# A change to a kernel

A Trainium2 kernel in Tile for eight cores. Each change is traced through the code before it is run; then its result is given, and at the end why.

## The inputs

From the reference program:

~~~python
kernel_name = 'mk_seq_postln_d1_jaxref_r4_20a0b9'
_drawn_inputs = setup_float32
def setup_float32(seed: int=0):
    np.random.seed(seed)
    _w = jnp.asarray
    def _L0_attn_setup():
        import jax, jax.numpy as jnp
        import numpy as np
        HIDDEN = 512
        KEY = 512
        EPS = 1e-05
        key = jax.random.key(0)
        k1, k2, k3 = jax.random.split(key, 3)
        B, S = (4, 512)
        x = jax.random.normal(k1, (B, S, HIDDEN), dtype=jnp.float32)
        bq = 1.0 / np.sqrt(HIDDEN)
        qkv = jax.random.uniform(k2, (HIDDEN, KEY * 3), minval=-bq, maxval=bq, dtype=jnp.float32)
        bo = 1.0 / np.sqrt(KEY)
        o_proj = jax.random.uniform(k3, (KEY, HIDDEN), minval=-bo, maxval=bo, dtype=jnp.float32)
        gamma = jnp.ones((HIDDEN,), dtype=jnp.float32)
        beta = jnp.zeros((HIDDEN,), dtype=jnp.float32)
        return {'x': x, 'qkv': qkv, 'o_proj': o_proj, 'gamma': gamma, 'beta': beta}
    _L0_attn_in = _L0_attn_setup()
    def _L0_ffn_setup():
        import jax, jax.numpy as jnp
        import numpy as np
        TOP_K = 2
        key = jax.random.key(0)
        ks = jax.random.split(key, 5)
        B, S, D, INTER, E = (4, 512, 512, 512, 8)
        x = jax.random.normal(ks[0], (B, S, D), dtype=jnp.float32)
        w1 = jax.random.normal(ks[1], (INTER, D), dtype=jnp.float32) * (1.0 / np.sqrt(D))
        w3 = jax.random.normal(ks[2], (INTER, INTER), dtype=jnp.float32) * (1.0 / np.sqrt(INTER))
        w2 = jax.random.normal(ks[3], (D, INTER), dtype=jnp.float32) * (1.0 / np.sqrt(INTER))
        wr = jax.random.normal(ks[4], (E, D), dtype=jnp.float32) * (1.0 / np.sqrt(D))
        return {'x': x, 'w1': w1, 'w3': w3, 'w2': w2, 'wr': wr}
    _L0_ffn_in = _L0_ffn_setup()
    _d = {'L0_attn_x': _L0_attn_in['x'], 'L0_attn_qkv': _L0_attn_in['qkv'], 'L0_attn_o_proj': _L0_attn_in['o_proj'], 'L0_attn_gamma': _L0_attn_in['gamma'], 'L0_attn_beta': _L0_attn_in['beta'], 'L0_ffn_w1': _L0_ffn_in['w1'], 'L0_ffn_w3': _L0_ffn_in['w3'], 'L0_ffn_w2': _L0_ffn_in['w2'], 'L0_ffn_wr': _L0_ffn_in['wr']}
    _x0 = _d['L0_attn_x']
    _d['L0_attn_x'] = jax.random.normal(jax.random.fold_in(jax.random.key(0), 1), (4, 2048, 512), dtype=_x0.dtype)
    del _x0
    return _d
def setup_float32(seed=0):
    import zlib
    import numpy as np
    out = dict(_drawn_inputs(seed))
    spreads = {'L0_attn_gamma': (1.0, 0.6), 'L0_attn_beta': (0.0, 0.504)}
    factors = {'L0_attn_qkv': 3.067, 'L0_attn_o_proj': 2.912, 'L0_ffn_w1': 8.0, 'L0_ffn_wr': 8.0}
    for name, (base, spread) in spreads.items():
        noise = np.random.default_rng([zlib.crc32(name.encode()), seed]).standard_normal(out[name].shape)
        drawn = base * np.exp(spread * noise) if base else spread * noise
        out[name] = jnp.asarray(drawn.astype(out[name].dtype))
    for name, factor in factors.items():
        out[name] = (out[name] * factor).astype(out[name].dtype)
    return out
def setup_inputs():
    return {k: jnp.asarray(v).astype(jnp.bfloat16) for k, v in setup_float32(0).items()}
~~~

## The kernel

This version passes the check below.

~~~python
import math
from contextlib import ExitStack
import numpy as np
import concourse.bass as bass
from concourse import masks, mybir
from concourse.libnrt import get_dma_mask_from_physical, logical_to_physical_core_id
F32 = mybir.dt.float32
BF16 = mybir.dt.bfloat16
ACT = mybir.ActivationFunctionType
ALU = mybir.AluOpType
AX = mybir.AxisListType
ENG = mybir.EngineType
P = 128
NS = 8
EPS = 1e-5
NEG = -1e30
CHIP = [list(range(8))]
def input_shard_spec():
    blk = ("hbm", ("core_a", "core_b"))
    return {
        "L0_attn_x": (("core_a", "core_b"), None, None),
        "L0_attn_o_proj": (None, "hbm"),
        "L0_ffn_w1": blk,
        "L0_ffn_w3": blk,
        "L0_ffn_w2": blk,
    }
def _mask_table():
    t = np.zeros((2, P, 2 * P), np.float32)
    s = np.arange(P)
    t[:, :, :P] = np.where(s[None, :] <= s[:, None], 0.0, NEG)
    t[0, :, P:] = NEG
    return t
def kernel(tc, ins, outs):
    nc = tc.nc
    out = outs[0]
    x = ins["L0_attn_x"]
    qkv, wo = ins["L0_attn_qkv"], ins["L0_attn_o_proj"]
    gam, bet = ins["L0_attn_gamma"], ins["L0_attn_beta"]
    w1, w3, w2, wr = (ins["L0_ffn_" + n] for n in ("w1", "w3", "w2", "wr"))
    isq = 1.0 / math.sqrt(512.0)
    table = nc.inline_tensor(_mask_table(), name="mask_table")
    par_sp = nc.sync.partition_id() % 2
    pid_pool = nc.gpsimd.partition_id()
    with ExitStack() as st:
        const = st.enter_context(tc.sbuf_pool(name="const", bufs=1))
        wk = st.enter_context(tc.sbuf_pool(name="wk", bufs=2))
        sm = st.enter_context(tc.sbuf_pool(name="sm", bufs=4))
        dr = st.enter_context(tc.tile_pool(name="dr", bufs=1, space=bass.MemoryType.DRAM))
        ps_s = st.enter_context(tc.psum_pool(name="ps_s", bufs=4))
        ps_t = st.enter_context(tc.psum_pool(name="ps_t", bufs=2))
        ps_m = st.enter_context(tc.psum_pool(name="ps_m", bufs=2))
        ident = const.tile([P, P], BF16, name="ident")
        masks.make_identity(nc, ident[:])
        nhalf = const.tile([P, 4], F32, name="nhalf")
        nc.gpsimd.memset(nhalf[:], -0.5)
        wqk = const.tile([P, 4, 1024], BF16, name="wqk")
        qv = qkv.rearrange("(b p) n -> p b n", p=P)
        xs = const.tile([P, 16, 512], BF16, name="xs")
        xr = x[0].rearrange("(j two q) f -> two q j f", two=2, q=P)
        xd = xs[:].rearrange("p (j two) f -> p two j f", two=2)
        def xload(w, j0, n):
            sel = par_sp if w == 0 else 1 - par_sp
            nc.sync.dma_start(xd[:, w, j0:j0 + n, :],
                              xr[bass.ds(sel, 1), :, j0:j0 + n, :].rearrange("o q j f -> q (o j) f"))
        nc.scalar.dma_start(wqk[:, :, 0:512], qv[:, :, 0:512])
        xload(0, 0, 2)
        xload(1, 0, 2)
        nc.scalar.dma_start(wqk[:, :, 512:1024], qv[:, :, 512:1024])
        g4 = const.tile([P, 4], BF16, name="g4")
        b4 = const.tile([P, 4], BF16, name="b4")
        nc.scalar.dma_start(g4[:], gam.rearrange("(b p) -> p b", p=P))
        nc.scalar.dma_start(b4[:], bet.rearrange("(b p) -> p b", p=P))
        xload(0, 2, 2)
        xload(1, 2, 2)
        wvn = const.tile([P, 512], BF16, name="wvn")
        nc.gpsimd.dma_start(wvn[:], qkv.rearrange("(b p) n -> b p n", p=P)[bass.ds(pid_pool // 2, 1), :, 1024:1536]
                            .rearrange("o p n -> p (o n)"))
        won = const.tile([P, 4, 256], BF16, name="won")
        nc.scalar.dma_start(won[:], wo.rearrange("(b p) n -> p b n", p=P))
        wn = const.tile([P, 3, 2, P], BF16, name="wn")
        for k, w in enumerate((w1, w3, w2)):
            nc.scalar.dma_start(wn[:, k], w.rearrange("(b p) n -> p b n", p=P))
        mask = const.tile([P, 2 * P], BF16, name="mask")
        nc.gpsimd.dma_start(mask[:], table[bass.ds(pid_pool % 2, 1)].rearrange("o p f -> p (o f)"))
        xload(0, 4, 2)
        xload(1, 4, 2)
        xload(0, 6, 2)
        xload(1, 6, 2)
        wrs = const.tile([8, 512], BF16, name="wrs")
        nc.scalar.dma_start(wrs[:], wr[:, :])
        iota8 = const.tile([P, 8], F32, name="iota8")
        nc.gpsimd.iota(iota8[:], [[1, 8]], base=0, channel_multiplier=0,
                       allow_small_or_imprecise_dtypes=True)
        frecv = const.tile([P, 8, 32], F32, name="frecv")
        nc.gpsimd.memset(frecv[:], 0.0)
        gf = const.tile([P, 4], F32, name="gf")
        gs = const.tile([P, 4], F32, name="gs")
        wqT = const.tile([P, 4, 512], BF16, name="wqT")
        wkT = const.tile([P, 4, 512], BF16, name="wkT")
        mm = const.tile([P, 4, 512], BF16, name="mm")
        dsb = const.tile([P, 4], BF16, name="dsb")
        csb = const.tile([P, 4], F32, name="csb")
        zs = const.tile([P, 16, 512], BF16, name="zs")
        zT = const.tile([P, 4, 2048], BF16, name="zT")
        yT = const.tile([P, 4, 1024], BF16, name="yT")
        wsh = const.tile([P, 4, 256], BF16, name="wsh")
        wall = const.tile([P, 8, 4, 256], BF16, name="wall")
        wvT = const.tile([P, 4, P], BF16, name="wvT")
        bbc = const.tile([P, 4, P], BF16, name="bbc")
        bo = const.tile([P, 512], F32, name="bo")
        xb = const.tile([P, NS, 512], F32, name="xb")
        x1 = const.tile([P, NS, 512], BF16, name="x1")
        x1T = const.tile([P, 4, NS * P], BF16, name="x1T")
        ot = const.tile([P, NS, 512], BF16, name="ot")
        wrT = const.tile([P, 4, 8], BF16, name="wrT")
        gate = const.tile([P, NS, 8], BF16, name="gate")
        lgs = const.tile([P, NS, 8], F32, name="lgs")
        h1 = const.tile([P, 4, NS * P], BF16, name="h1")
        fs = const.tile([P, 32], F32, name="fs")
        recv = dr.tile([NS, 7, P, 512], BF16, name="recv")
        def wfull(k, b):
            return wall[:, 2 * b:2 * b + 2, k, :]
        def wcols(k, b, c):
            return wall[:, 2 * b + c // 2, k, (c % 2) * P:(c % 2 + 1) * P]
        def transpose512(dst, src):
            for c2 in range(2):
                pt = ps_t.tile([P, 2, 4, P], BF16, name="pt")
                for ci in range(2):
                    for b in range(4):
                        c = 2 * c2 + ci
                        nc.tensor.transpose(pt[:, ci, b, :], src[:, b, c * P:(c + 1) * P], ident[:])
                nc.scalar.copy(dst[:, 2 * c2:2 * c2 + 2, :], pt[:].rearrange("p a b q -> p a (b q)"))
        def fold_qk():
            for i in range(4):
                pm = ps_m.tile([P, 512], F32, name="pm")
                for k in range(4):
                    nc.tensor.matmul(pm[:], lhsT=wqT[:, k, i * P:(i + 1) * P], rhs=wkT[:, k, :],
                                     start=k == 0, stop=k == 3)
                nc.scalar.activation(mm[:, i, :], pm[:], ACT.Identity, scale=gs[:, i:i + 1])
        def fold_c():
            pd = ps_s.tile([P, 4], F32, name="s")
            for k in range(4):
                for i in range(4):
                    nc.tensor.matmul(pd[:, k:k + 1], lhsT=wqk[:, i, k * P:(k + 1) * P], rhs=b4[:, i:i + 1],
                                     start=i == 0, stop=i == 3)
            nc.vector.tensor_scalar(dsb[:], pd[:], isq, None, ALU.mult)
            pc = ps_s.tile([P, 4], F32, name="s")
            for j in range(4):
                for k in range(4):
                    nc.tensor.matmul(pc[:, j:j + 1], lhsT=wkT[:, k, j * P:(j + 1) * P], rhs=dsb[:, k:k + 1],
                                     start=k == 0, stop=k == 3)
            nc.vector.tensor_tensor(csb[:], pc[:], gf[:], ALU.mult)
        def prep_blocks():
            pt = ps_t.tile([P, 4, P], BF16, name="pt")
            for v in range(4):
                nc.tensor.transpose(pt[:, v, :], wvn[:, v * P:(v + 1) * P], ident[:])
            nc.scalar.copy(wvT[:], pt[:])
            pt = ps_t.tile([P, 3, 2, P], BF16, name="pt")
            for k in range(3):
                for b in range(2):
                    nc.tensor.transpose(pt[:, k, b, :], wn[:, k, b, :], ident[:])
            nc.scalar.copy(wsh[:, 1:4, :], pt[:].rearrange("p k b q -> p k (b q)"))
            pw = ps_m.tile([P, 256], F32, name="pm")
            for v in range(4):
                nc.tensor.matmul(pw[:], lhsT=wvT[:, v, :], rhs=won[:, v, :], start=v == 0, stop=v == 3)
            nc.scalar.copy(wsh[:, 0, :], pw[:])
        mvs = {}
        def ln_stats(h):
            mv = sm.tile([P, 4, 2], F32, name="mv")
            rs = sm.tile([P, 4], F32, name="rs")
            for t in range(4):
                stt = sm.tile([P, 6], F32, name="stt")
                nc.vector.bn_stats(stt[:], xs[:, 4 * h + t, :])
                nc.vector.bn_aggr(mv[:, t, :], stt[:])
            nc.gpsimd.tensor_scalar(rs[:], mv[:, :, 1], EPS, None, ALU.add)
            nc.gpsimd.tensor_tensor(rs[:], rs[:], nhalf[:], ALU.pow)
            mvs[h] = (mv, rs)
        def ln_z(h):
            mv, rs = mvs[h]
            for t in range(4):
                nc.vector.tensor_scalar(zs[:, 4 * h + t, :], xs[:, 4 * h + t, :], mv[:, t, 0:1], rs[:, t:t + 1],
                                        ALU.subtract, ALU.mult)
        def z_transpose(j):
            pt = ps_t.tile([P, 4, 2, P], BF16, name="pt")
            for t in range(2):
                for b in range(4):
                    nc.tensor.transpose(pt[:, b, t, :], zs[:, 2 * j + t, b * P:(b + 1) * P], ident[:])
            nc.scalar.copy(zT[:, :, j * 256:(j + 1) * 256], pt[:].rearrange("p b t q -> p b (t q)"))
        def yproj(g):
            for jb in range(4):
                py = ps_m.tile([P, 256], F32, name="pm")
                for i in range(4):
                    rhs = zT[:, i, g * 512:(g + 1) * 512].rearrange("p (j w q) -> p j w q", w=2, q=P)[:, :, 0, :]
                    nc.tensor.matmul(py[:], lhsT=mm[:, i, jb * P:(jb + 1) * P], rhs=rhs, start=i == 0, stop=i == 3)
                nc.scalar.activation(yT[:, jb, g * 256:(g + 1) * 256], py[:], ACT.Identity,
                                     scale=gf[:, jb:jb + 1], bias=csb[:, jb:jb + 1])
        S = {}
        def scores(j):
            nk = (2 * j + 2) * P
            nch = (nk + 511) // 512
            mx = sm.tile([P, 4], F32, name="mx")
            ss = []
            for c in range(nch):
                lo, hi = c * 512, min(nk, c * 512 + 512)
                s = ps_s.tile([P, 512], F32, name="s")
                last = c == nch - 1
                for b in range(4):
                    nc.tensor.matmul(s[:, 0:hi - lo], lhsT=yT[:, b, j * P:(j + 1) * P], rhs=zT[:, b, lo:hi],
                                     start=b == 0, stop=b == 3 and not last)
                if last:
                    nc.tensor.matmul(s[:, hi - lo - 256:hi - lo], lhsT=ident[:], rhs=mask[:],
                                     start=False, stop=True)
                nc.vector.reduce_max(mx[:, c:c + 1], s[:, 0:hi - lo], axis=AX.X)
                ss.append((s, lo, hi))
            S[j] = dict(ss=ss, mx=mx, nch=nch)
        def expo(j):
            d = S[j]
            nch = d["nch"]
            nm = sm.tile([P, 1], F32, name="nm")
            nc.vector.tensor_reduce(nm[:], d["mx"][:, 0:nch], axis=AX.X, op=ALU.max, negate=True)
            pr = wk.tile([P, 2048], BF16, name="pr")
            l4 = sm.tile([P, 4], F32, name="l4")
            for c, (s, lo, hi) in enumerate(d["ss"]):
                nc.scalar.activation(pr[:, lo:hi], s[:, 0:hi - lo], ACT.Exp, bias=nm[:], scale=1.0,
                                     accum_out=l4[:, c:c + 1])
            d.update(pr=pr, l4=l4)
        def ptrans(j):
            d = S[j]
            prT = wk.tile([P, 16, P], BF16, name="prT")
            nt = 2 * j + 2
            for t0 in range(0, nt, 8):
                n = min(8, nt - t0)
                pt = ps_t.tile([P, 8, P], BF16, name="pt")
                for t in range(n):
                    nc.tensor.transpose(pt[:, t, :], d["pr"][:, (t0 + t) * P:(t0 + t + 1) * P], ident[:])
                if t0 == 0:
                    nc.vector.tensor_copy(prT[:, t0:t0 + n, :], pt[:, 0:n, :])
                else:
                    nc.scalar.copy(prT[:, t0:t0 + n, :], pt[:, 0:n, :])
            d["prT"] = prT
        def av(j):
            d = S[j]
            nt = 2 * j + 2
            po = ps_m.tile([P, 4, P], F32, name="pm")
            for b in range(4):
                for t in range(nt):
                    nc.tensor.matmul(po[:, b, :], lhsT=zs[:, t, b * P:(b + 1) * P], rhs=d["prT"][:, t, :],
                                     start=t == 0, stop=t == nt - 1)
            ls = sm.tile([P, 1], F32, name="ls")
            nc.vector.reduce_sum(ls[:], d["l4"][:, 0:d["nch"]], axis=AX.X)
            ri = sm.tile([P, 1], F32, name="ri")
            nc.vector.reciprocal(ri[:], ls[:])
            oT = wk.tile([P, 4, P], BF16, name="oT")
            nc.vector.tensor_tensor(oT[:], po[:], gf[:].unsqueeze(2).to_broadcast([P, 4, P]), ALU.mult)
            d.update(oT=oT, ri=ri)
        def wvo(j):
            d = S[j]
            pu = ps_m.tile([P, 512], F32, name="pm")
            for b in range(4):
                nc.tensor.matmul(pu[:], lhsT=d["oT"][:, b, :], rhs=wfull(0, b), start=b == 0, stop=b == 3)
            u = wk.tile([P, 512], F32, name="u")
            nc.vector.scalar_tensor_tensor(u[:], pu[:], d["ri"][:], xb[:, j, :], ALU.mult, ALU.add)
            stt = sm.tile([P, 6], F32, name="stt")
            mv = sm.tile([P, 2], F32, name="mv2")
            nc.vector.bn_stats(stt[:], u[:])
            nc.vector.bn_aggr(mv[:], stt[:])
            rr = sm.tile([P, 2], F32, name="rr")
            nc.gpsimd.tensor_scalar(rr[:, 0:1], mv[:, 1:2], EPS, None, ALU.add)
            nc.gpsimd.tensor_scalar(rr[:, 1:2], mv[:, 1:2], 1.0 + EPS, EPS * EPS, ALU.mult, ALU.add)
            nc.gpsimd.tensor_tensor(rr[:], rr[:], nhalf[:, 0:2], ALU.pow)
            d.update(u=u, mv=mv, rr=rr)
        def norm(j):
            d = S[j]
            mv, rr, u = d["mv"], d["rr"], d["u"]
            nc.vector.tensor_scalar(x1[:, j, :], u[:], mv[:, 0:1], rr[:, 0:1], ALU.subtract, ALU.mult)
            nb = sm.tile([P, 1], F32, name="nb")
            nc.vector.tensor_scalar(nb[:], mv[:, 0:1], rr[:, 1:2], -1.0, ALU.mult, ALU.mult)
            nc.scalar.activation(ot[:, j, :], u[:], ACT.Identity, scale=rr[:, 1:2], bias=nb[:])
        def x1_transpose(j):
            pt = ps_t.tile([P, 4, P], BF16, name="pt")
            for b in range(4):
                nc.tensor.transpose(pt[:, b, :], x1[:, j, b * P:(b + 1) * P], ident[:])
            nc.vector.tensor_copy(x1T[:, :, j * P:(j + 1) * P], pt[:])
        def logits(j):
            pl = ps_m.tile([P, 8], F32, name="pm")
            for b in range(4):
                nc.tensor.matmul(pl[:], lhsT=x1T[:, b, j * P:(j + 1) * P], rhs=wrT[:, b, :],
                                 start=b == 0, stop=b == 3)
            nc.vector.tensor_copy(lgs[:, j, :], pl[:])
        def gates(g):
            js = slice(4 * g, 4 * g + 4)
            m8 = sm.tile([P, 4, 8], F32, name="m8")
            i8 = sm.tile([P, 4, 8], mybir.dt.uint32, name="i8")
            for t in range(4):
                nc.vector.max(m8[:, t, :], lgs[:, 4 * g + t, :])
                nc.vector.max_index(i8[:, t, :], m8[:, t, :], lgs[:, 4 * g + t, :])
            idf = sm.tile([P, 4, 2], F32, name="idf")
            nc.vector.tensor_copy(idf[:], i8[:, :, 0:2])
            df = sm.tile([P, 4], F32, name="df")
            nc.vector.tensor_tensor(df[:], m8[:, :, 0], m8[:, :, 1], ALU.subtract)
            th = sm.tile([P, 4], F32, name="th")
            nc.scalar.activation(th[:], df[:], ACT.Tanh, scale=0.5)
            gg = sm.tile([P, 4, 2], F32, name="gg")
            nc.vector.tensor_scalar(gg[:, :, 0], th[:], 0.5, 0.5, ALU.mult, ALU.add)
            nc.vector.tensor_scalar(gg[:, :, 1], th[:], -0.5, 0.5, ALU.mult, ALU.add)
            oh = sm.tile([P, 2, 4, 8], F32, name="oh")
            for k in range(2):
                nc.vector.tensor_tensor(oh[:, k], iota8[:].unsqueeze(1).to_broadcast([P, 4, 8]),
                                        idf[:, :, k:k + 1].to_broadcast([P, 4, 8]), ALU.is_equal)
                nc.vector.tensor_tensor(oh[:, k], oh[:, k], gg[:, :, k:k + 1].to_broadcast([P, 4, 8]), ALU.mult)
            nc.vector.tensor_tensor(gate[:, js, :], oh[:, 0], oh[:, 1], ALU.add)
        def ffn1(g):
            for ib in range(4):
                ph = ps_s.tile([P, 512], F32, name="s")
                for b in range(4):
                    nc.tensor.matmul(ph[:], lhsT=wcols(1, b, ib), rhs=x1T[:, b, g * 512:(g + 1) * 512],
                                     start=b == 0, stop=b == 3)
                nc.scalar.activation(h1[:, ib, g * 512:(g + 1) * 512], ph[:], ACT.Silu)
        def ffn2(j):
            ph = ps_s.tile([P, 512], F32, name="s")
            for b in range(4):
                nc.tensor.matmul(ph[:], lhsT=h1[:, b, j * P:(j + 1) * P], rhs=wfull(2, b),
                                 start=b == 0, stop=b == 3)
            h2 = wk.tile([P, 512], BF16, name="h2")
            nc.scalar.activation(h2[:], ph[:], ACT.Silu)
            S[j]["h2"] = h2
        facc = []
        def facc_add(j):
            if not facc:
                facc.append(ps_m.tile([P, 4, 8], F32, name="pm"))
            for b in range(4):
                nc.tensor.matmul(facc[0][:, b, :], lhsT=S[j]["h2"][:, b * P:(b + 1) * P], rhs=gate[:, j, :],
                                 start=j == 0 and b == 0, stop=j == NS - 1 and b == 3, skip_group_check=True)
        outr = out.rearrange("b (j two q) f -> b two j q f", two=2, q=P)
        def send(cc, arm, dst_ap, src_ap, sem):
            dst = logical_to_physical_core_id(arm.logical - arm.logical % 8)
            cc.remote_dma(dst_ap, src_ap, remote_sem=sem, pid=dst % 8, routing_id=arm.pa.rid,
                          dma_engine_mask=get_dma_mask_from_physical(arm.pa.phys, dst))
        def arrivals(arm):
            return sum(get_dma_mask_from_physical(logical_to_physical_core_id(arm.logical + r),
                                                  arm.pa.phys).bit_count() for r in range(1, 8))
        def gather(cc, j):
            for arm in tc.SwitchCoreId([ENG.Pool], n=128):
                me = arm.logical % 8
                if me:
                    if j < NS:
                        send(cc, arm, recv[j, me - 1], ot[:, j, :], cc.sems[j])
                    else:
                        send(cc, arm, frecv[:, me, :], fs[:], cc.sems[NS])
                    continue
                if j == 0:
                    cc.wait_entry_barrier(synchronizes=[recv[:], frecv[:]])
                    nc.gpsimd.dma_start(outr[0, 0, 0, 8:P], ot[8:P, 0, :])
                elif j < NS:
                    nc.gpsimd.dma_start(outr[0, 0, j], ot[:, j, :])
                if j > 0:
                    cc.wait_inc(cc.sems[j - 1], arrivals(arm), acquire=[recv[j - 1]])
                    nc.gpsimd.dma_start(outr[0, 1, j - 1], recv[j - 1, 0])
                    nc.gpsimd.dma_start(outr[1:4, :, j - 1], recv[j - 1, 1:7].rearrange("(b t) q f -> b t q f", t=2))
                if j == NS:
                    cc.wait_inc(cc.sems[NS], arrivals(arm), acquire=[frecv[:]])
        ordered = {ENG.PE, ENG.Activation, ENG.DVE}
        with tc.manual_schedule(engines=ordered):
            nc.scalar.activation(gs[:, 0:1], nhalf[:, 0:1], ACT.Exp)
            ln_stats(0)
            nc.vector.tensor_copy(gf[:], g4[:])
            nc.vector.tensor_scalar(gs[:], g4[:], isq, None, ALU.mult)
            transpose512(wqT, wqk[:, :, 0:512])
            transpose512(wkT, wqk[:, :, 512:1024])
            fold_qk()
            ln_z(0)
            ln_stats(1)
            fold_c()
            prep_blocks()
            with tc.collective(replica_groups=CHIP, shared_outs=[wall[:]], sems=1) as cc:
                inc = cc.remote_dma_broadcast_einops(
                    wall[:].rearrange("p r k c -> p r (k c)"), wsh[:].rearrange("p k c -> p (k c)"),
                    remote_sem=cc.sems[0], repeat="R p f -> S p R f")
                cc.wait_inc(cc.sems[0], inc, acquire=[wall[:]])
            z_transpose(0)
            z_transpose(1)
            yproj(0)
            ln_z(1)
            scores(0)
            z_transpose(2)
            z_transpose(3)
            yproj(1)
            expo(0)
            ptr = ps_m.tile([P, 4, 8], BF16, name="pm")
            for b in range(4):
                nc.tensor.transpose(ptr[:, b, :], wrs[:, b * P:(b + 1) * P], ident[0:8, 0:8])
            nc.vector.tensor_copy(wrT[:], ptr[:])
            nc.vector.tensor_copy(bbc[:], b4[:].unsqueeze(2).to_broadcast([P, 4, P]))
            with tc.collective(replica_groups=CHIP, shared_outs=[recv[:], frecv[:]], sems=NS + 1) as cc:
                for j in range(1, NS + 3):
                    if j < NS:
                        scores(j)
                    if 0 <= j - 1 < NS:
                        ptrans(j - 1)
                    if j < NS:
                        expo(j)
                    if j == 1:
                        ln_stats(2)
                        ln_z(2)
                        z_transpose(4)
                        z_transpose(5)
                        yproj(2)
                    if j == 2:
                        ln_stats(3)
                        ln_z(3)
                        z_transpose(6)
                        z_transpose(7)
                        yproj(3)
                        pb = ps_m.tile([P, 512], F32, name="pm")
                        for b in range(4):
                            nc.tensor.matmul(pb[:], lhsT=bbc[:, b, :], rhs=wfull(0, b), start=b == 0, stop=b == 3)
                        nc.vector.tensor_copy(bo[:], pb[:])
                        for s in range(NS):
                            nc.gpsimd.tensor_scalar(xb[:, s, :], xs[:, 2 * s, :], 2.0, None, ALU.mult)
                            nc.gpsimd.tensor_tensor(xb[:, s, :], xb[:, s, :], bo[:], ALU.add)
                    if 0 <= j - 2 < NS:
                        wvo(j - 2)
                    if 0 <= j - 3 < NS:
                        x1_transpose(j - 3)
                        logits(j - 3)
                    if 0 <= j - 1 < NS:
                        av(j - 1)
                    if j == NS:
                        ffn1(0)
                        gates(0)
                    if j == NS + 1:
                        for t in range(4):
                            ffn2(t)
                    if 0 <= j - 2 < NS:
                        norm(j - 2)
                    if 0 <= j - 3 < NS:
                        gather(cc, j - 3)
                x1_transpose(NS - 1)
                logits(NS - 1)
                for t in range(4):
                    facc_add(t)
                gates(1)
                ffn1(1)
                for t in range(4, NS):
                    ffn2(t)
                    if t > 4:
                        facc_add(t - 1)
                facc_add(NS - 1)
                nc.vector.tensor_copy(fs[:], facc[0][:].rearrange("p b e -> p (b e)"))
                gather(cc, NS)
            nc.vector.tensor_copy(frecv[:, 0, :], fs[:])
            fsf = const.tile([P, 32], F32, name="fsf")
            fsum = const.tile([P, 32], BF16, name="fsum")
            nc.vector.tensor_reduce(fsf[:], frecv[:].rearrange("p r c -> p c r"), axis=AX.X, op=ALU.add)
            nc.vector.tensor_copy(fsum[:], fsf[:])
            pf = ps_s.tile([8, 512], F32, name="s")
            for b in range(4):
                nc.tensor.matmul(pf[:], lhsT=fsum[:, b * 8:(b + 1) * 8], rhs=wfull(3, b), start=b == 0, stop=b == 3)
            fin = const.tile([8, 512], F32, name="fin")
            nc.vector.tensor_tensor(fin[:], pf[:], x1[0:8, 0, :], ALU.add)
            st8 = const.tile([8, 6], F32, name="st8")
            mv8 = const.tile([8, 2], F32, name="mv8")
            r8 = const.tile([8, 1], F32, name="r8")
            nc.vector.bn_stats(st8[:], fin[:])
            nc.vector.bn_aggr(mv8[:], st8[:])
            nc.gpsimd.tensor_scalar(r8[:], mv8[:, 1:2], EPS, None, ALU.add)
            nc.gpsimd.tensor_tensor(r8[:], r8[:], nhalf[0:8, 0:1], ALU.pow)
            fo = const.tile([8, 512], BF16, name="fo")
            nc.vector.tensor_scalar(fo[:], fin[:], mv8[:, 0:1], r8[:], ALU.subtract, ALU.mult)
            nc.sync.dma_start(out[0, 0:8, :], fo[:])
~~~

## The check

Each version is built for the chip and then run in the instruction-level simulator with its race detector on. The run must end, and the outputs must be finite and agree with the reference within bounds. A version can fail by a data race, a semaphore race, a deadlock, NaN or inf, wrong values, a read of memory that it has not written, or a refusal by the build. The simulator fills memory that was never written with NaN and refuses most reads of bytes that still belong to an earlier tile. Tile gives a tile its slot at its first write; tiles of one tag take their slots in the order in which the code first writes them, while other ready work may be reordered; a deadlock over slots is found when the kernel is built. The race detector takes semaphore waits and drains, with what follows from them, as order. Queue order serves between TensorE's matmuls and transposes, except in the row-tile case below; on another engine it does not order a compute instruction's write after an earlier compute instruction's read, whatever the distance. It also counts as data races, when nothing orders them, two engines on one PSUM bank and 32-partition quadrant, reads included; two matmuls from different row tiles of one tiling mode into one bank and quadrant; and two Pool instructions in which different Q7 cores both read or both write the same 16 partitions, the cores being counted from each operand's start partition. A wait on an engine's compute instruction covers its earlier compute instructions. Most reads of SBUF or PSUM bytes last written under another tensor's name are refused, padding included.

## Change 1, to the kernel above

~~~diff
--- before.py
+++ after.py
@@ -44,7 +44,8 @@
     with ExitStack() as st:
         const = st.enter_context(tc.sbuf_pool(name="const", bufs=1))
         wk = st.enter_context(tc.sbuf_pool(name="wk", bufs=2))
-        sm = st.enter_context(tc.sbuf_pool(name="sm", bufs=4))
+        sm = st.enter_context(tc.sbuf_pool(name="sm", bufs=8))
+        wo_ = st.enter_context(tc.sbuf_pool(name="wo_", bufs=4))
         dr = st.enter_context(tc.tile_pool(name="dr", bufs=1, space=bass.MemoryType.DRAM))
         ps_s = st.enter_context(tc.psum_pool(name="ps_s", bufs=4))
         ps_t = st.enter_context(tc.psum_pool(name="ps_t", bufs=2))
@@ -63,31 +64,33 @@
             nc.sync.dma_start(xd[:, w, j0:j0 + n, :],
                               xr[bass.ds(sel, 1), :, j0:j0 + n, :].rearrange("o q j f -> q (o j) f"))
         nc.scalar.dma_start(wqk[:, :, 0:512], qv[:, :, 0:512])
-        xload(0, 0, 2)
-        xload(1, 0, 2)
-        nc.scalar.dma_start(wqk[:, :, 512:1024], qv[:, :, 512:1024])
         g4 = const.tile([P, 4], BF16, name="g4")
         b4 = const.tile([P, 4], BF16, name="b4")
+        xload(0, 0, 1)
+        xload(1, 0, 1)
+        nc.sync.dma_start(wqk[:, :, 512:1024], qv[:, :, 512:1024])
         nc.scalar.dma_start(g4[:], gam.rearrange("(b p) -> p b", p=P))
         nc.scalar.dma_start(b4[:], bet.rearrange("(b p) -> p b", p=P))
+        xload(0, 1, 1)
+        xload(1, 1, 1)
         xload(0, 2, 2)
         xload(1, 2, 2)
         wvn = const.tile([P, 512], BF16, name="wvn")
         nc.gpsimd.dma_start(wvn[:], qkv.rearrange("(b p) n -> b p n", p=P)[bass.ds(pid_pool // 2, 1), :, 1024:1536]
                             .rearrange("o p n -> p (o n)"))
+        mask = const.tile([P, 2 * P], BF16, name="mask")
+        nc.gpsimd.dma_start(mask[:], table[bass.ds(pid_pool % 2, 1)].rearrange("o p f -> p (o f)"))
         won = const.tile([P, 4, 256], BF16, name="won")
-        nc.scalar.dma_start(won[:], wo.rearrange("(b p) n -> p b n", p=P))
+        nc.sync.dma_start(won[:], wo.rearrange("(b p) n -> p b n", p=P))
         wn = const.tile([P, 3, 2, P], BF16, name="wn")
         for k, w in enumerate((w1, w3, w2)):
-            nc.scalar.dma_start(wn[:, k], w.rearrange("(b p) n -> p b n", p=P))
-        mask = const.tile([P, 2 * P], BF16, name="mask")
-        nc.gpsimd.dma_start(mask[:], table[bass.ds(pid_pool % 2, 1)].rearrange("o p f -> p (o f)"))
+            nc.sync.dma_start(wn[:, k], w.rearrange("(b p) n -> p b n", p=P))
         xload(0, 4, 2)
         xload(1, 4, 2)
         xload(0, 6, 2)
         xload(1, 6, 2)
         wrs = const.tile([8, 512], BF16, name="wrs")
-        nc.scalar.dma_start(wrs[:], wr[:, :])
+        nc.sync.dma_start(wrs[:], wr[:, :])
         iota8 = const.tile([P, 8], F32, name="iota8")
         nc.gpsimd.iota(iota8[:], [[1, 8]], base=0, channel_multiplier=0,
                        allow_small_or_imprecise_dtypes=True)
@@ -129,7 +132,11 @@
                     for b in range(4):
                         c = 2 * c2 + ci
                         nc.tensor.transpose(pt[:, ci, b, :], src[:, b, c * P:(c + 1) * P], ident[:])
-                nc.scalar.copy(dst[:, 2 * c2:2 * c2 + 2, :], pt[:].rearrange("p a b q -> p a (b q)"))
+                view = pt[:].rearrange("p a b q -> p a (b q)")
+                if c2 == 0:
+                    nc.scalar.copy(dst[:, 0:2, :], view)
+                else:
+                    nc.vector.tensor_copy(dst[:, 2:4, :], view)
         def fold_qk():
             for i in range(4):
                 pm = ps_m.tile([P, 512], F32, name="pm")
@@ -137,13 +144,14 @@
                     nc.tensor.matmul(pm[:], lhsT=wqT[:, k, i * P:(i + 1) * P], rhs=wkT[:, k, :],
                                      start=k == 0, stop=k == 3)
                 nc.scalar.activation(mm[:, i, :], pm[:], ACT.Identity, scale=gs[:, i:i + 1])
-        def fold_c():
+        def fold_d():
             pd = ps_s.tile([P, 4], F32, name="s")
             for k in range(4):
                 for i in range(4):
                     nc.tensor.matmul(pd[:, k:k + 1], lhsT=wqk[:, i, k * P:(k + 1) * P], rhs=b4[:, i:i + 1],
                                      start=i == 0, stop=i == 3)
             nc.vector.tensor_scalar(dsb[:], pd[:], isq, None, ALU.mult)
+        def fold_c():
             pc = ps_s.tile([P, 4], F32, name="s")
             for j in range(4):
                 for k in range(4):
@@ -165,34 +173,36 @@
                 nc.tensor.matmul(pw[:], lhsT=wvT[:, v, :], rhs=won[:, v, :], start=v == 0, stop=v == 3)
             nc.scalar.copy(wsh[:, 0, :], pw[:])
         mvs = {}
-        def ln_stats(h):
-            mv = sm.tile([P, 4, 2], F32, name="mv")
-            rs = sm.tile([P, 4], F32, name="rs")
-            for t in range(4):
+        def ln_stats(g):
+            mv = sm.tile([P, 2, 2], F32, name="mv")
+            rs = sm.tile([P, 2], F32, name="rs")
+            for t in range(2):
                 stt = sm.tile([P, 6], F32, name="stt")
-                nc.vector.bn_stats(stt[:], xs[:, 4 * h + t, :])
+                nc.vector.bn_stats(stt[:], xs[:, 2 * g + t, :])
                 nc.vector.bn_aggr(mv[:, t, :], stt[:])
             nc.gpsimd.tensor_scalar(rs[:], mv[:, :, 1], EPS, None, ALU.add)
-            nc.gpsimd.tensor_tensor(rs[:], rs[:], nhalf[:], ALU.pow)
-            mvs[h] = (mv, rs)
-        def ln_z(h):
-            mv, rs = mvs[h]
-            for t in range(4):
-                nc.vector.tensor_scalar(zs[:, 4 * h + t, :], xs[:, 4 * h + t, :], mv[:, t, 0:1], rs[:, t:t + 1],
+            nc.gpsimd.tensor_tensor(rs[:], rs[:], nhalf[:, 0:2], ALU.pow)
+            mvs[g] = (mv, rs)
+        def ln_z(g):
+            mv, rs = mvs[g]
+            for t in range(2):
+                nc.vector.tensor_scalar(zs[:, 2 * g + t, :], xs[:, 2 * g + t, :], mv[:, t, 0:1], rs[:, t:t + 1],
                                         ALU.subtract, ALU.mult)
+        def residual(j):
+            nc.vector.scalar_tensor_tensor(xb[:, j, :], xs[:, 2 * j, :], 2.0, bo[:], ALU.mult, ALU.add)
         def z_transpose(j):
             pt = ps_t.tile([P, 4, 2, P], BF16, name="pt")
             for t in range(2):
                 for b in range(4):
                     nc.tensor.transpose(pt[:, b, t, :], zs[:, 2 * j + t, b * P:(b + 1) * P], ident[:])
             nc.scalar.copy(zT[:, :, j * 256:(j + 1) * 256], pt[:].rearrange("p b t q -> p b (t q)"))
-        def yproj(g):
+        def yproj(j0, n):
             for jb in range(4):
-                py = ps_m.tile([P, 256], F32, name="pm")
+                py = ps_m.tile([P, n * P], F32, name="pm")
                 for i in range(4):
-                    rhs = zT[:, i, g * 512:(g + 1) * 512].rearrange("p (j w q) -> p j w q", w=2, q=P)[:, :, 0, :]
+                    rhs = zT[:, i, j0 * 256:(j0 + n) * 256].rearrange("p (j w q) -> p j w q", w=2, q=P)[:, :, 0, :]
                     nc.tensor.matmul(py[:], lhsT=mm[:, i, jb * P:(jb + 1) * P], rhs=rhs, start=i == 0, stop=i == 3)
-                nc.scalar.activation(yT[:, jb, g * 256:(g + 1) * 256], py[:], ACT.Identity,
+                nc.scalar.activation(yT[:, jb, j0 * P:(j0 + n) * P], py[:], ACT.Identity,
                                      scale=gf[:, jb:jb + 1], bias=csb[:, jb:jb + 1])
         S = {}
         def scores(j):
@@ -250,7 +260,7 @@
             nc.vector.reduce_sum(ls[:], d["l4"][:, 0:d["nch"]], axis=AX.X)
             ri = sm.tile([P, 1], F32, name="ri")
             nc.vector.reciprocal(ri[:], ls[:])
-            oT = wk.tile([P, 4, P], BF16, name="oT")
+            oT = wo_.tile([P, 4, P], BF16, name="oT")
             nc.vector.tensor_tensor(oT[:], po[:], gf[:].unsqueeze(2).to_broadcast([P, 4, P]), ALU.mult)
             d.update(oT=oT, ri=ri)
         def wvo(j):
@@ -258,7 +268,7 @@
             pu = ps_m.tile([P, 512], F32, name="pm")
             for b in range(4):
                 nc.tensor.matmul(pu[:], lhsT=d["oT"][:, b, :], rhs=wfull(0, b), start=b == 0, stop=b == 3)
-            u = wk.tile([P, 512], F32, name="u")
+            u = wo_.tile([P, 512], F32, name="u")
             nc.vector.scalar_tensor_tensor(u[:], pu[:], d["ri"][:], xb[:, j, :], ALU.mult, ALU.add)
             stt = sm.tile([P, 6], F32, name="stt")
             mv = sm.tile([P, 2], F32, name="mv2")
@@ -359,88 +369,150 @@
                     nc.gpsimd.dma_start(outr[1:4, :, j - 1], recv[j - 1, 1:7].rearrange("(b t) q f -> b t q f", t=2))
                 if j == NS:
                     cc.wait_inc(cc.sems[NS], arrivals(arm), acquire=[frecv[:]])
-        ordered = {ENG.PE, ENG.Activation, ENG.DVE}
+        ordered = {ENG.PE, ENG.Activation, ENG.DVE, ENG.Pool}
         with tc.manual_schedule(engines=ordered):
             nc.scalar.activation(gs[:, 0:1], nhalf[:, 0:1], ACT.Exp)
+            transpose512(wqT, wqk[:, :, 0:512])
             ln_stats(0)
             nc.vector.tensor_copy(gf[:], g4[:])
             nc.vector.tensor_scalar(gs[:], g4[:], isq, None, ALU.mult)
-            transpose512(wqT, wqk[:, :, 0:512])
+            fold_d()
             transpose512(wkT, wqk[:, :, 512:1024])
+            ln_stats(1)
+            ln_z(0)
             fold_qk()
-            ln_z(0)
-            ln_stats(1)
             fold_c()
+            ln_stats(2)
+            ln_z(1)
+            z_transpose(0)
+            yproj(0, 1)
+            z_transpose(1)
+            yproj(1, 1)
+            ln_stats(3)
+            ln_z(2)
             prep_blocks()
             with tc.collective(replica_groups=CHIP, shared_outs=[wall[:]], sems=1) as cc:
                 inc = cc.remote_dma_broadcast_einops(
                     wall[:].rearrange("p r k c -> p r (k c)"), wsh[:].rearrange("p k c -> p (k c)"),
                     remote_sem=cc.sems[0], repeat="R p f -> S p R f")
                 cc.wait_inc(cc.sems[0], inc, acquire=[wall[:]])
-            z_transpose(0)
-            z_transpose(1)
-            yproj(0)
-            ln_z(1)
             scores(0)
+            ln_z(3)
             z_transpose(2)
+            expo(0)
+            scores(1)
             z_transpose(3)
-            yproj(1)
-            expo(0)
+            yproj(2, 2)
+            ptrans(0)
+            expo(1)
+            ln_stats(4)
+            scores(2)
+            av(0)
+            ptrans(1)
+            expo(2)
+            ln_z(4)
+            ln_stats(5)
+            scores(3)
+            av(1)
+            z_transpose(4)
+            ptrans(2)
+            expo(3)
+            ln_z(5)
+            ln_stats(6)
+            z_transpose(5)
+            yproj(4, 2)
+            av(2)
+            ln_z(6)
+            ln_stats(7)
             ptr = ps_m.tile([P, 4, 8], BF16, name="pm")
             for b in range(4):
                 nc.tensor.transpose(ptr[:, b, :], wrs[:, b * P:(b + 1) * P], ident[0:8, 0:8])
             nc.vector.tensor_copy(wrT[:], ptr[:])
             nc.vector.tensor_copy(bbc[:], b4[:].unsqueeze(2).to_broadcast([P, 4, P]))
+            scores(4)
+            ptrans(3)
+            expo(4)
+            ln_z(7)
+            z_transpose(6)
+            z_transpose(7)
+            yproj(6, 2)
+            pb = ps_m.tile([P, 512], F32, name="pm")
+            for b in range(4):
+                nc.tensor.matmul(pb[:], lhsT=bbc[:, b, :], rhs=wfull(0, b), start=b == 0, stop=b == 3)
+            nc.vector.tensor_copy(bo[:], pb[:])
+            residual(0)
+            wvo(0)
+            residual(1)
+            residual(2)
+            av(3)
+            residual(3)
             with tc.collective(replica_groups=CHIP, shared_outs=[recv[:], frecv[:]], sems=NS + 1) as cc:
-                for j in range(1, NS + 3):
-                    if j < NS:
-                        scores(j)
-                    if 0 <= j - 1 < NS:
-                        ptrans(j - 1)
-                    if j < NS:
-                        expo(j)
-                    if j == 1:
-                        ln_stats(2)
-                        ln_z(2)
-                        z_transpose(4)
-                        z_transpose(5)
-                        yproj(2)
-                    if j == 2:
-                        ln_stats(3)
-                        ln_z(3)
-                        z_transpose(6)
-                        z_transpose(7)
-                        yproj(3)
-                        pb = ps_m.tile([P, 512], F32, name="pm")
-                        for b in range(4):
-                            nc.tensor.matmul(pb[:], lhsT=bbc[:, b, :], rhs=wfull(0, b), start=b == 0, stop=b == 3)
-                        nc.vector.tensor_copy(bo[:], pb[:])
-                        for s in range(NS):
-                            nc.gpsimd.tensor_scalar(xb[:, s, :], xs[:, 2 * s, :], 2.0, None, ALU.mult)
-                            nc.gpsimd.tensor_tensor(xb[:, s, :], xb[:, s, :], bo[:], ALU.add)
-                    if 0 <= j - 2 < NS:
-                        wvo(j - 2)
-                    if 0 <= j - 3 < NS:
-                        x1_transpose(j - 3)
-                        logits(j - 3)
-                    if 0 <= j - 1 < NS:
-                        av(j - 1)
-                    if j == NS:
-                        ffn1(0)
-                        gates(0)
-                    if j == NS + 1:
-                        for t in range(4):
-                            ffn2(t)
-                    if 0 <= j - 2 < NS:
-                        norm(j - 2)
-                    if 0 <= j - 3 < NS:
-                        gather(cc, j - 3)
-                x1_transpose(NS - 1)
-                logits(NS - 1)
+                scores(5)
+                wvo(1)
+                ptrans(4)
+                expo(5)
+                norm(0)
+                wvo(2)
+                av(4)
+                norm(1)
+                gather(cc, 0)
+                residual(4)
+                x1_transpose(0)
+                scores(6)
+                wvo(3)
+                ptrans(5)
+                expo(6)
+                norm(2)
+                x1_transpose(1)
+                wvo(4)
+                gather(cc, 1)
+                av(5)
+                norm(3)
+                residual(5)
+                x1_transpose(2)
+                gather(cc, 2)
+                scores(7)
+                ptrans(6)
+                wvo(5)
+                expo(7)
+                norm(4)
+                x1_transpose(3)
+                residual(6)
                 for t in range(4):
-                    facc_add(t)
+                    logits(t)
+                av(6)
+                norm(5)
+                gather(cc, 3)
+                residual(7)
+                ffn1(0)
+                ptrans(7)
+                wvo(6)
+                x1_transpose(4)
+                gates(0)
+                av(7)
+                norm(6)
+                x1_transpose(5)
+                gather(cc, 4)
+                ffn2(0)
+                ffn2(1)
+                wvo(7)
+                facc_add(0)
+                facc_add(1)
+                ffn2(2)
+                x1_transpose(6)
+                gather(cc, 5)
+                ffn2(3)
+                norm(7)
+                facc_add(2)
+                for t in range(4, 7):
+                    logits(t)
+                facc_add(3)
+                x1_transpose(7)
+                logits(7)
+                ffn1(1)
+                gather(cc, 6)
                 gates(1)
-                ffn1(1)
+                gather(cc, 7)
                 for t in range(4, NS):
                     ffn2(t)
                     if t > 4:
~~~

### Trace

1. The hunks in order.
   - Pools: `sm` goes from 4 to 8 bufs. A new SBUF pool `wo_` (4 bufs) appears.
   - Loads: x's first chunk splits into `xload(w, 0, 1)` and `xload(w, 1, 1)`. The second `wqk` half, `won`, `wn` and `wrs` move to the sync queue. `mask` is loaded earlier.
   - `transpose512`: the c2 = 1 half is evacuated by VectorE.
   - `fold_c` splits into `fold_d` and `fold_c`, with tag `s` in each.
   - `ln_stats`/`ln_z` take pairs of tiles (8 groups). `residual` is new on VectorE. `yproj(j0, n)` has tag `pm` of n*128 columns.
   - `oT` and `u` move to `wo_`.
   - `ordered` gains Pool, and the whole schedule is rewritten.

2. Loads. `xd[:, w, j0:j0 + n, :]` with (0,1), (1,1), (2,2), (4,2), (6,2) for w = 0 and 1 covers j = 0..7 exactly once, so xs tiles 0..15 are all written. `sel` is built from the sync engine's own partition id, and these loads stay on sync. `wqk` columns 0:512 and 512:1024 are disjoint. `g4` and `b4` are created before their loads. The moved loads copy bf16 to bf16, so no cast lands on a hardware queue. `mask`, which casts F32 to BF16, stays on gpsimd, where the Trainium skill puts casts. Closed.

3. Is the new evacuation legal? `pt` is [P,2,4,128] bf16, 2048 bytes, one bank. `nc.vector.tensor_copy(dst[:, 2:4, :], view)` reads [P,2,512] bf16 from PSUM into SBUF. The PSUM page allows VectorE reads of any dtype. The c2 = 0 and c2 = 1 tiles sit in different `pt` slots, so ScalarE and VectorE read different banks.

4. Pair statistics. `mv` is [P,2,2], `rs` [P,2], and `nhalf[:, 0:2]` matches. Group 0 covers tiles 0 and 1, group 3 covers 6 and 7, group 7 covers 14 and 15. Eight groups in 8 slots means `mv` and `rs` never recycle, although stats run ahead of `ln_z`. `stt` recycles, but each is consumed by the next `bn_aggr`.

5. Does any z or y arrive late? z_transpose(0) follows ln_z(0), 1 follows ln_z(1), 2 follows ln_z(2), 3 follows ln_z(3), 4 and 5 follow ln_z(4) and ln_z(5), 6 and 7 follow ln_z(6) and ln_z(7). `yproj(0,1)` reads zT columns 0:256 and writes yT 0:128. `yproj(2,2)` reads 512:1024 and writes 256:512, after z_transpose(3). `yproj(6,2)` reads 1536:2048 and writes 768:1024. scores(0) needs zT 0:256; scores(4) needs 0:1280, after z_transpose(4); scores(7) needs 0:2048. All are written earlier in code order. `mm` and `csb` precede the first yproj: fold_qk, fold_c, then z_transpose(0). `dsb` comes from fold_d, before fold_c, and `gf` is copied before both.

6. Four engines now follow code order, so a slot deadlock needs a first write placed before the last read that frees its slot. Tag by tag:
   - `s`, 4 slots: scores use 1,1,2,2,3,3,4,4 chunks. expo(0) precedes scores(1), expo(3) precedes scores(4), expo(5) precedes scores(6), expo(6) precedes scores(7), expo(7) precedes ffn1(0). `pd` and `pc` are read at once.
   - `pr`, 2 slots: ptrans(j-1) always precedes expo(j).
   - `prT`, 2 slots: av(0) precedes ptrans(1), and so on to av(6), ptrans(7).
   - `oT`, 4 slots: av(0), av(1), av(2), wvo(0), av(3), wvo(1), wvo(2), av(4). At av(4), slot 0 has been freed by wvo(0). Later av(7) needs wvo(3), which is earlier.
   - `u`, 4 slots: wvo(4) needs norm(0), which is earlier; wvo(7) needs norm(3), also earlier.
   - `l4`, `mx`, `ri`, `rr`, `mv2`: eight uses in eight slots.

7. Does `facc` choke `pm`? It takes one of two slots at facc_add(0), which comes after wvo(7). Later `pm` tiles are only the four `pl` of logits(4..7), each copied to `lgs` at once, and they fit the other slot. `facc` alone owns its bank, so its single `start` at j = 0, b = 0 is not undone by another group's start. The final copy to `fs` ends it.

8. `h2`, 2 slots: ffn2(0), ffn2(1), facc_add(0), facc_add(1), ffn2(2), ffn2(3), facc_add(2), facc_add(3), ffn2(4), ffn2(5), facc_add(4), ffn2(6), ending with facc_add(7). ffn2(2) finds slot 0 freed by facc_add(0). Each index is added exactly once. gates(0) precedes facc_add(0) and gates(1) precedes facc_add(4). No trip sticks.

9. Residual and tail. `residual(j)` multiplies bf16 xs by 2.0 and adds F32 `bo`, both SBUF operands from partition 0, which the Vector page's quadrant rule accepts. `bo` is written just before residual(0). residual(1..3) precede the collective; residual(4), (5), (6), (7) each precede their wvo. The value equals the removed Pool pair's. x1_transpose(j) always follows norm(j): 3 after norm(4), 6 after norm(6), 7 after norm(7). logits(0..3) follow x1_transpose(3), and ffn1(1) follows x1_transpose(7). `wrT` is written before all logits.

10. Can an ordered Pool hang across cores? The first `cc.wait_inc` on `wall` follows the send, which beside the entry synchronisation needs only `wsh`. Pool's ln_stats(0..3) stand before it and ln_stats(4..7) after it, and nothing feeding `wsh` needs the later ones. On core 0, gather(j) waits `cc.sems[j - 1]`; peers raise it from gather(j-1), which needs their norm(j-1). Peers never wait for core 0's later steps: beyond the entry synchronisation and `wall` they only send. Core 0's Pool therefore stalls, delaying its own `rr`, but peers advance. Calls run 0..7 and then NS. How the builder places the entry signals is not printed.

11. Is `ot` complete at each gather? gather(0) follows norm(1), gather(3) follows norm(5), gather(7) follows norm(7). Each send's source is tracked as a read. `wall` reads (pb, wvo) follow the acquiring wait.

12. Space: const is about 158 KiB, wk 18, wo_ 12, sm about 8. That is near 196 KiB against 208 and fits. PSUM stays at 4 + 2 + 2 banks.

13. The riskiest change is Pool in `ordered` with core 0's arrival waits between rstd work. It closes because peers reach `send(cc, arm, recv[j, me - 1], ...)` without depending on core 0's later results. Slot orders all point backwards. No fault was found; the remaining doubt is the unprinted collective entry. The forecast is a pass.

Verdict before the run: it passes the check (chance of passing: 86 in 100).

### Result

The version passed the check.

## Why change 1 passed

A near version deadlocked:

~~~text
concourse.bass_interp.DeadlockException: Deadlock detected!
Tile oT_706 (needed by I-707, InstTensorTensor from kernel.py::263) is waiting for a slot of tag 'oT' (without tag= or offset=, a tile's tag is its name) of pool 'wk' (bufs=2); all of that tag's slots are held by oT_542, oT_604.
If the tiles on a line above must be live at the same time, raise bufs= for their tag or give some of them another tag.
Core 0, ins I-708, InstTensorScalarPtr from kernel.py::188 deadlocked waiting for instruction I-707, InstTensorTensor from kernel.py::263 to start in instruction I-708
[cut]
~~~

From that version to this one:

~~~diff
--- before.py
+++ after.py
@@ -45,5 +45,6 @@
         const = st.enter_context(tc.sbuf_pool(name="const", bufs=1))
         wk = st.enter_context(tc.sbuf_pool(name="wk", bufs=2))
-        sm = st.enter_context(tc.sbuf_pool(name="sm", bufs=4))
+        sm = st.enter_context(tc.sbuf_pool(name="sm", bufs=8))
+        wo_ = st.enter_context(tc.sbuf_pool(name="wo_", bufs=4))
         dr = st.enter_context(tc.tile_pool(name="dr", bufs=1, space=bass.MemoryType.DRAM))
         ps_s = st.enter_context(tc.psum_pool(name="ps_s", bufs=4))
@@ -260,5 +261,5 @@
             ri = sm.tile([P, 1], F32, name="ri")
             nc.vector.reciprocal(ri[:], ls[:])
-            oT = wk.tile([P, 4, P], BF16, name="oT")
+            oT = wo_.tile([P, 4, P], BF16, name="oT")
             nc.vector.tensor_tensor(oT[:], po[:], gf[:].unsqueeze(2).to_broadcast([P, 4, P]), ALU.mult)
             d.update(oT=oT, ri=ri)
@@ -268,5 +269,5 @@
             for b in range(4):
                 nc.tensor.matmul(pu[:], lhsT=d["oT"][:, b, :], rhs=wfull(0, b), start=b == 0, stop=b == 3)
-            u = wk.tile([P, 512], F32, name="u")
+            u = wo_.tile([P, 512], F32, name="u")
             nc.vector.scalar_tensor_tensor(u[:], pu[:], d["ri"][:], xb[:, j, :], ALU.mult, ALU.add)
             stt = sm.tile([P, 6], F32, name="stt")
~~~

What broke in the near version was slot rotation for `oT`. The new order runs `av` well ahead of `wvo`: `av(0)`, `av(1)` and `av(2)` all come before `wvo(0)`, and `oT` is released only when the matmuls of its `wvo` have read it. With `oT = wo_.tile([P, 4, P], BF16, name="oT")` and `wo_` at `bufs=4`, three tiles are live before `wvo(0)`, and each later `av` finds a slot whose `wvo` stands earlier in the order. `u` needs at most two at once: `norm(j)` precedes `wvo(j+2)`.

The near version kept `oT` in `wk`, `bufs=2`. Its message says `oT_706` waits while `oT_542, oT_604` hold both slots: the third `av`, `av(2)`, needs a slot that only `wvo(0)` or `wvo(1)` can free, and both follow it. TensorE and VectorE are both in `ordered`: on TensorE the matmuls of `wvo(0)` stand behind `z_transpose(6)`, which reads what `ln_z(6)` writes, and `ln_z(6)` is VectorE work placed after `av(2)` (the message's I-708), so nothing can pass. The deciding rule, that a tile waits for a free slot of its tag, is in the message. In the kernel before the change `wvo(j - 2)` ran before `av(j - 1)`, so two slots sufficed.

Core 0's arrivals close no circle: `cc.wait_inc` only declares a coming count, and the later accesses to `recv[j - 1]`, two DMAs that Pool issues, wait for it, while the peers' sends need nothing from core 0's later work.

The trace in hindsight. Step 6 decided it: its `oT` line gives three live tiles before wvo(0), and four slots hold them. Steps 10 and 13 are right that core 0's Pool can stall between rstd work, but step 10 does not say where: here, on the slots `cc.sems[j - 1]` and without `block_collective=True`, `cc.wait_inc` itself executes nothing, and the stall is at the `nc.gpsimd.dma_start` that reads `recv[j - 1]`, since Pool issues it and is in `ordered`. Step 6's "eight uses in eight slots" holds for each of `mx`, `l4`, `ri`, `rr` and `mv2`. Step 12's total of near 196 KiB is approximate but within the limit. The pass settles the doubt over the collective entry for the simulator; no chip run is shown. Step 10 rested on that unprinted placement.

To carry over. When a hand-ordered schedule moves a producer several trips ahead of its consumer, count the tiles of each tag live at each first write, the new one included, and compare with that tag's `bufs`.
